# A change to a kernel

A Trainium2 kernel in Tile. Each change is traced through the code before it is run; then its result is given, and at the end why.

## The reference

~~~python
import numpy as np
import jax
import jax.numpy as jnp
def _softmax(x, axis=-1):
    return jax.nn.softmax(x, axis=axis)
def _gelu(x):
    return jax.nn.gelu(x, approximate=True)
def _silu(x):
    return jax.nn.silu(x)
def _sigmoid(x):
    return jax.nn.sigmoid(x)
def _layernorm(x, axis=-1, eps=1e-5):
    m = jnp.mean(x, axis=axis, keepdims=True)
    v = jnp.var(x, axis=axis, keepdims=True)
    return (x - m) / jnp.sqrt(v + eps)
def _scatter_add(tgt, idx, src, axis=0):
    return tgt.at[idx].add(src)
def _segment_sum(src, seg, n):
    return jax.ops.segment_sum(src, seg, n)
kernel_name = 'mk_adj_preln_d2_adj_512_87f22c'
def setup_inputs(seed: int = 0):
    np.random.seed(seed)
    _w = jnp.asarray
    def _rec_inputs():
        import jax
        import jax.numpy as jnp
        _gk = jax.random.key(seed)
        x = -0.0002928 + 1 * jax.random.normal(jax.random.fold_in(_gk, 1), (64, 256, 512), jnp.float32)
        _w = (1.0 + jnp.arange(256, dtype=jnp.float32)) ** -0.5
        _w = _w / _w.mean()
        _pij = jnp.clip(0.015625 * _w[:, None] * _w[None, :], 0.0, 1.0)
        _a = jax.random.uniform(jax.random.fold_in(_gk, 2), (64, 256, 256)) < _pij
        adj = _a
        return x, adj
    x, adj = _rec_inputs()
    def _L0_gnn_setup():
        import jax, jax.numpy as jnp
        import numpy as np
        QUERY_DIM = 512
        HEADS = 4
        DIM_HEAD = 64
        INNER = HEADS * DIM_HEAD
        B, N = (4, 2048)
        key = jax.random.key(seed)
        ks = jax.random.split(key, 6)
        s = 1.0 / np.sqrt(QUERY_DIM)
        x = jax.random.normal(ks[0], (B, N, QUERY_DIM), dtype=jnp.float32)
        adjacency_mask = jax.random.randint(ks[1], (B, N, N), 0, 2) > 0
        Wq = jax.random.normal(ks[2], (QUERY_DIM, INNER), dtype=jnp.float32) * s
        Wk = jax.random.normal(ks[3], (QUERY_DIM, INNER), dtype=jnp.float32) * s
        Wv = jax.random.normal(ks[4], (QUERY_DIM, INNER), dtype=jnp.float32) * s
        Wo = jax.random.normal(ks[5], (INNER, QUERY_DIM), dtype=jnp.float32) * (1.0 / np.sqrt(INNER))
        bo = jnp.zeros((QUERY_DIM,), dtype=jnp.float32)
        return {'x': x, 'adjacency_mask': adjacency_mask, 'Wq': Wq, 'Wk': Wk, 'Wv': Wv, 'Wo': Wo, 'bo': bo}
    _L0_gnn_all = _L0_gnn_setup()
    _L0_gnn_in = {k: v for k, v in _L0_gnn_all.items() if k in ('Wq', 'Wk', 'Wv', 'Wo', 'bo', )}
    del _L0_gnn_all
    def _L1_gnn_setup():
        import jax, jax.numpy as jnp
        import numpy as np
        EMB = 512
        HEADS = 8
        HEAD_DIM = 64
        INNER = HEADS * HEAD_DIM
        B, S = (2, 2048)
        SCALE = HEAD_DIM ** (-0.5)
        MIN_SCORE = -1000000000.0
        LN_EPS = 1e-05
        key = jax.random.key(seed)
        ks = jax.random.split(key, 6)
        x = jax.random.normal(ks[0], (B, S, EMB), dtype=jnp.float32)
        graph_mask = jax.random.uniform(ks[1], (B, S, S)) < 0.05
        gamma = jnp.ones((EMB,), jnp.float32)
        beta = jnp.zeros((EMB,), jnp.float32)
        w_qkv = jax.random.normal(ks[2], (3 * INNER, EMB), jnp.float32) * EMB ** (-0.5)
        w_out = jax.random.normal(ks[3], (EMB, INNER), jnp.float32) * INNER ** (-0.5)
        b_out = jnp.zeros((EMB,), jnp.float32)
        return {'x': x, 'graph_mask': graph_mask, 'gamma': gamma, 'beta': beta, 'w_qkv': w_qkv, 'w_out': w_out, 'b_out': b_out}
    _L1_gnn_all = _L1_gnn_setup()
    _L1_gnn_in = {k: v for k, v in _L1_gnn_all.items() if k in ('gamma', 'beta', 'w_qkv', 'w_out', 'b_out', )}
    del _L1_gnn_all
    return {
        "x": x,
        "adj": adj,
        "L0_gnn_Wq": _L0_gnn_in["Wq"],
        "L0_gnn_Wk": _L0_gnn_in["Wk"],
        "L0_gnn_Wv": _L0_gnn_in["Wv"],
        "L0_gnn_Wo": _L0_gnn_in["Wo"],
        "L0_gnn_bo": _L0_gnn_in["bo"],
        "L1_gnn_gamma": _L1_gnn_in["gamma"],
        "L1_gnn_beta": _L1_gnn_in["beta"],
        "L1_gnn_w_qkv": _L1_gnn_in["w_qkv"],
        "L1_gnn_w_out": _L1_gnn_in["w_out"],
        "L1_gnn_b_out": _L1_gnn_in["b_out"],
    }
def reference(x, adj, L0_gnn_Wq, L0_gnn_Wk, L0_gnn_Wv, L0_gnn_Wo, L0_gnn_bo, L1_gnn_gamma, L1_gnn_beta, L1_gnn_w_qkv, L1_gnn_w_out, L1_gnn_b_out):
    import jax
    import jax.numpy as jnp
    def _L0_gnn_ref(x, adjacency_mask, Wq, Wk, Wv, Wo, bo):
        import jax, jax.numpy as jnp
        import numpy as np
        QUERY_DIM = 512
        HEADS = 4
        DIM_HEAD = 64
        INNER = HEADS * DIM_HEAD
        B, N = (4, 2048)
        scale = DIM_HEAD ** (-0.5)
        def split_heads(t):
            b, n, _ = t.shape
            return t.reshape(b, n, HEADS, DIM_HEAD).transpose(0, 2, 1, 3)
        q = split_heads(x @ Wq)
        k = split_heads(x @ Wk)
        v = split_heads(x @ Wv)
        sim = jnp.einsum('bhid,bhjd->bhij', q, k) * scale
        neg = -jnp.finfo(sim.dtype).max
        sim = jnp.where(adjacency_mask[:, None, :, :], sim, neg)
        attn = jax.nn.softmax(sim, axis=-1)
        out = jnp.einsum('bhij,bhjd->bhid', attn, v)
        out = out.transpose(0, 2, 1, 3).reshape(x.shape[0], x.shape[1], INNER)
        return out @ Wo + bo
    def _L1_gnn_ref(x, graph_mask, gamma, beta, w_qkv, w_out, b_out):
        import jax, jax.numpy as jnp
        import numpy as np
        EMB = 512
        HEADS = 8
        HEAD_DIM = 64
        INNER = HEADS * HEAD_DIM
        B, S = (2, 2048)
        SCALE = HEAD_DIM ** (-0.5)
        MIN_SCORE = -1000000000.0
        LN_EPS = 1e-05
        bsz, seq_len, _ = x.shape
        mu = jnp.mean(x, axis=-1, keepdims=True)
        var = jnp.mean(jnp.square(x - mu), axis=-1, keepdims=True)
        h = (x - mu) * jax.lax.rsqrt(var + LN_EPS) * gamma + beta
        qkv = h @ w_qkv.T
        q, k, v = jnp.split(qkv, 3, axis=-1)
        q = q.reshape(bsz, seq_len, HEADS, HEAD_DIM)
        k = k.reshape(bsz, seq_len, HEADS, HEAD_DIM)
        v = v.reshape(bsz, seq_len, HEADS, HEAD_DIM)
        scores = jnp.einsum('bihd,bjhd->bhij', q, k) * SCALE
        eye = jnp.eye(seq_len, dtype=bool)[None]
        mask = graph_mask | eye
        scores = jnp.where(mask[:, None], scores, MIN_SCORE)
        probs = jax.nn.softmax(scores, axis=-1)
        out = jnp.einsum('bhij,bjhd->bihd', probs, v)
        out = out.reshape(bsz, seq_len, INNER)
        return out @ w_out.T + b_out
    h = jnp.maximum(_layernorm(x, axis=-1), 0.0)
    x = x + _L0_gnn_ref(h, adj, L0_gnn_Wq, L0_gnn_Wk, L0_gnn_Wv, L0_gnn_Wo, L0_gnn_bo)
    h = jnp.maximum(_layernorm(x, axis=-1), 0.0)
    x = x + _L1_gnn_ref(h, adj, L1_gnn_gamma, L1_gnn_beta, L1_gnn_w_qkv, L1_gnn_w_out, L1_gnn_b_out)
    return x
~~~

## The kernel

This version passes the check below.

~~~python
from contextlib import ExitStack
import concourse.bass as bass
import concourse.tile as tile
from concourse import mybir
from concourse.masks import make_identity
from concourse._compat import with_exitstack
FP = mybir.dt.float32
BF = mybir.dt.bfloat16
U8 = mybir.dt.uint8
I32 = mybir.dt.int32
AF = mybir.ActivationFunctionType
ALU = mybir.AluOpType
EPS = 1e-5
BIG = 1e30
SMAX = 3e38
LIMIT = 1e20
@with_exitstack
def general_path(
    ctx: ExitStack,
    tc: tile.TileContext,
    x: bass.AP,
    adj: bass.AP,
    wq: bass.AP,
    wk: bass.AP,
    wv: bass.AP,
    wo: bass.AP,
    bo: bass.AP,
    gamma: bass.AP,
    beta: bass.AP,
    w_qkv: bass.AP,
    w_out: bass.AP,
    b_out: bass.AP,
    out: bass.AP,
):
    nc = tc.nc
    P = 128
    B, N, D = x.shape
    DH = 64
    G = 2
    NIC = N // P
    NT = G * NIC
    T = G * N
    NC = D // P
    I0 = wq.shape[1]
    I1 = w_out.shape[1]
    PR0, PR1 = I0 // P, I1 // P
    SCALE = DH ** -0.5
    const = ctx.enter_context(tc.tile_pool(name="gconst", bufs=1))
    io = ctx.enter_context(tc.tile_pool(name="gio", bufs=1))
    act = ctx.enter_context(tc.tile_pool(name="gact", bufs=1))
    sm = ctx.enter_context(tc.tile_pool(name="gsm", bufs=2))
    stat = ctx.enter_context(tc.tile_pool(name="gstat", bufs=2))
    ps_sc = ctx.enter_context(tc.tile_pool(name="gps_sc", bufs=3, space=bass.MemoryType.PSUM))
    ps_pt = ctx.enter_context(tc.tile_pool(name="gps_pt", bufs=2, space=bass.MemoryType.PSUM))
    ps_mm = ctx.enter_context(tc.tile_pool(name="gps_mm", bufs=3, space=bass.MemoryType.PSUM))
    ident = const.tile([P, P], FP, name="ident")
    make_identity(nc, ident)
    offdiag = const.tile([P, NIC, N], FP, name="offdiag")
    nc.gpsimd.memset(offdiag, 1.0)
    for t in range(NIC):
        nc.gpsimd.tensor_scalar(
            offdiag[:, t, t * P:(t + 1) * P], ident, -1.0, 1.0, op0=ALU.mult, op1=ALU.add
        )
    mhalf = const.tile([P, NT], FP, name="mhalf")
    nc.gpsimd.memset(mhalf, -0.5)
    wqkv0 = const.tile([P, NC, 3, I0], FP, name="wqkv0")
    for k, w in enumerate((wq, wk, wv)):
        nc.scalar.dma_start(wqkv0[:, :, k, :], w.rearrange("(c p) o -> p c o", p=P))
    wo0 = const.tile([P, PR0, D], FP, name="wo0")
    nc.scalar.dma_start(wo0, wo.rearrange("(c p) o -> p c o", p=P))
    def row(v, name):
        t = const.tile([P, D], FP, name=name)
        nc.scalar.dma_start(t, bass.AP(tensor=v.tensor, offset=v.offset, ap=[[0, P], [1, D]]))
        return t
    bo_b = row(bo, "bo_b")
    bout_b = row(b_out, "bout_b")
    gb = const.tile([P, 2, NC], FP, name="gb")
    wqkv1 = const.tile([P, NC, 3 * I1], FP, name="wqkv1")
    wo1 = const.tile([P, PR1, D], FP, name="wo1")
    def late_weights():
        gbr = const.tile([2 * NC, P], FP, name="gbr")
        nc.scalar.dma_start(gbr[:NC], gamma.rearrange("(c p) -> c p", p=P))
        nc.scalar.dma_start(gbr[NC:], beta.rearrange("(c p) -> c p", p=P))
        pg = ps_mm.tile([P, 2, NC], FP, name="mm")
        nc.tensor.transpose(pg.rearrange("p a c -> p (a c)"), gbr, ident[:2 * NC, :2 * NC])
        nc.vector.tensor_copy(gb, pg)
        for src, dst in ((w_qkv, wqkv1), (w_out, wo1)):
            rows, nin = src.shape[0] // P, src.shape[1] // P
            for r0 in range(0, rows, 4):
                wr = act.tile([P, 4, src.shape[1]], FP, name="wr", tag=("h1", "oT1")[r0 // 4 % 2])
                nc.scalar.dma_start(wr, src[r0 * P:(r0 + 4) * P].rearrange("(r p) i -> p r i", p=P))
                for c in range(nin):
                    pw = ps_mm.tile([P, 4 * P], FP, name="mm")
                    for r in range(4):
                        nc.tensor.transpose(
                            pw[:, r * P:(r + 1) * P], wr[:, r, c * P:(c + 1) * P], ident
                        )
                    nc.vector.tensor_copy(dst[:, c, r0 * P:(r0 + 4) * P], pw)
    def moments(src, name):
        mv = stat.tile([P, NT, 2], FP, name=name)
        for t in range(NT):
            bs = stat.tile([P, 6], FP, name="bs")
            nc.vector.bn_stats(bs, src[:, t, :])
            nc.vector.bn_aggr(mv[:, t, :], bs)
        return mv
    def rsqrt(var, name):
        r = stat.tile([P, NT], FP, name=name)
        nc.gpsimd.tensor_tensor(r, var, mhalf, ALU.pow)
        return r
    def center_scale(dst, src, mv, r):
        for t in range(NT):
            nc.vector.tensor_scalar(
                dst[:, t, :], src[:, t, :], mv[:, t, 0:1], r[:, t:t + 1],
                op0=ALU.subtract, op1=ALU.mult,
            )
    def transposed(h, name, evacuate):
        hT = act.tile([P, NC, T], FP, name=name)
        for c in range(NC):
            ph = ps_mm.tile([P, T], FP, name="mm")
            for t in range(NT):
                nc.tensor.transpose(ph[:, t * P:(t + 1) * P], h[:, t, c * P:(c + 1) * P], ident)
            evacuate(hT[:, c, :], ph, c)
        return hT
    def project(hT, w, inner, lyr):
        pairs = inner // P
        qT = act.tile([P, pairs, T], FP, name=f"qT{lyr}")
        kT = act.tile([P, pairs, T], FP, name=f"kT{lyr}")
        v = act.tile([P, NT, inner], FP, name=f"v{lyr}")
        for pr in range(pairs):
            for k, dst in ((0, qT), (1, kT)):
                pp = ps_mm.tile([P, T], FP, name="mm")
                for c in range(NC):
                    nc.tensor.matmul(
                        pp, w(c, k)[:, pr * P:(pr + 1) * P], hT[:, c, :],
                        start=(c == 0), stop=(c == NC - 1),
                    )
                nc.scalar.copy(dst[:, pr, :], pp)
        for t in range(NT):
            pv = ps_mm.tile([P, T], FP, name="mm")
            for c in range(NC):
                nc.tensor.matmul(
                    pv[:, :inner], hT[:, c, t * P:(t + 1) * P], w(c, 2),
                    start=(c == 0), stop=(c == NC - 1),
                )
            nc.scalar.copy(v[:, t, :], pv[:, :inner])
        return qT, kT, v
    def probs(qT, kT, neg, g, pr):
        sc = [ps_sc.tile([P, NIC, N], FP, name="sc") for _ in range(2)]
        for ic in range(NIC):
            for e in range(2):
                rows = slice(e * DH, (e + 1) * DH)
                i0 = g * N + ic * P
                nc.tensor.matmul(
                    sc[e][:, ic, :], qT[rows, pr, i0:i0 + P], kT[rows, pr, g * N:(g + 1) * N],
                    start=True, stop=True,
                )
        pm = sm.tile([P, 2, NIC, N], FP, name="pm")
        st = stat.tile([P, 3, 2, NIC], FP, name="st")
        for e in range(2):
            for ic in range(NIC):
                nc.vector.tensor_tensor_reduce(
                    out=pm[:, e, ic, :], in0=sc[e][:, ic, :], in1=neg[:, g * NIC + ic, :],
                    scale=-SCALE, scalar=SMAX, op0=ALU.add, op1=ALU.min,
                    accum_out=st[:, 0, e, ic:ic + 1],
                )
                nc.scalar.activation(
                    pm[:, e, ic, :], pm[:, e, ic, :], AF.Exp,
                    bias=st[:, 0, e, ic:ic + 1], scale=-1.0,
                    accum_out=st[:, 1, e, ic:ic + 1],
                )
            nc.vector.reciprocal(st[:, 2, e, :], st[:, 1, e, :])
            for ic in range(NIC):
                nc.vector.tensor_scalar(
                    pm[:, e, ic, :], pm[:, e, ic, :], st[:, 2, e, ic:ic + 1], None, op0=ALU.mult
                )
        return pm
    def weigh(pm, v, oT, g, pr):
        pT = sm.tile([P, 2, NIC, N], FP, name="pT")
        for e in range(2):
            pp = ps_pt.tile([P, NIC, N], FP, name="pt")
            for jc in range(NIC):
                for ic in range(NIC):
                    nc.tensor.transpose(
                        pp[:, jc, ic * P:(ic + 1) * P], pm[:, e, ic, jc * P:(jc + 1) * P], ident
                    )
            nc.vector.tensor_copy(pT[:, e], pp)
        po = ps_mm.tile([P, T], FP, name="mm")
        for jc in range(NIC):
            for e in range(2):
                c0 = pr * P + e * DH
                nc.tensor.matmul(
                    po[e * DH:(e + 1) * DH, :N], v[:, g * NIC + jc, c0:c0 + DH], pT[:, e, jc, :],
                    start=(jc == 0), stop=(jc == NIC - 1),
                )
        nc.scalar.copy(oT[:, pr, g * N:(g + 1) * N], po[:, :N])
    def attend(qkv, neg, pairs, lyr):
        qT, kT, v = qkv
        oT = act.tile([P, pairs, T], FP, name=f"oT{lyr}")
        units = [(g, pr) for g in range(G) for pr in range(pairs)]
        pending = []
        for u in units:
            pending.append((probs(qT, kT, neg, *u), u))
            if len(pending) > 2:
                pm, w = pending.pop(0)
                weigh(pm, v, oT, *w)
        for pm, w in pending:
            weigh(pm, v, oT, *w)
        return oT
    def combine(oT, w, pairs, res):
        for t in range(NT):
            po = ps_mm.tile([P, T], FP, name="mm")
            for pr in range(pairs):
                nc.tensor.matmul(
                    po[:, :D], oT[:, pr, t * P:(t + 1) * P], w[:, pr, :],
                    start=(pr == 0), stop=(pr == pairs - 1),
                )
            nc.vector.tensor_tensor(res[:, t, :], po[:, :D], res[:, t, :], ALU.add)
    def prepare(xt, ad):
        n0 = io.tile([P, NT, N], FP, name="n0")
        nc.gpsimd.tensor_scalar(n0, ad, -1.0, BIG, op0=ALU.add, op1=ALU.mult)
        n1 = io.tile([P, NT, N], FP, name="n1")
        for g in range(G):
            nc.gpsimd.tensor_tensor(
                n1[:, g * NIC:(g + 1) * NIC, :], n0[:, g * NIC:(g + 1) * NIC, :], offdiag, ALU.mult
            )
        mv = moments(xt, "mv0")
        ve = stat.tile([P, NT], FP, name="ve0")
        nc.vector.tensor_scalar(ve, mv[:, :, 1], EPS, None, op0=ALU.add)
        h = act.tile([P, NT, D], FP, name="h0")
        center_scale(h, xt, mv, rsqrt(ve, "r0"))
        for t in range(NT):
            nc.gpsimd.tensor_tensor(xt[:, t, :], xt[:, t, :], bo_b, ALU.add)
        hT = transposed(
            h, "hT0", lambda d, p, c: nc.scalar.activation(d, p, AF.Relu)
        )
        qkv = project(hT, lambda c, k: wqkv0[:, c, k, :], I0, 0)
        return n0, n1, qkv
    def layer1_front(x1):
        mv = moments(x1, "mv1")
        ge = act.tile([P, NT, D], FP, name="h1")
        for t in range(NT):
            nc.vector.tensor_scalar(
                ge[:, t, :], x1[:, t, :], mv[:, t, 0:1], 0.0, op0=ALU.subtract, op1=ALU.max
            )
        mg = moments(ge, "mg")
        ve = stat.tile([P, NT], FP, name="ve1")
        nc.vector.tensor_scalar(ve, mv[:, :, 1], EPS, EPS, op0=ALU.add, op1=ALU.mult)
        nc.vector.tensor_tensor(ve, ve, mg[:, :, 1], ALU.add)
        center_scale(ge, ge, mg, rsqrt(ve, "r1"))
        for t in range(NT):
            nc.gpsimd.tensor_tensor(x1[:, t, :], x1[:, t, :], bout_b, ALU.add)
        return ge
    def layer1_project(ge):
        hT = transposed(
            ge, "hT1",
            lambda d, p, c: nc.vector.tensor_scalar(
                d, p, gb[:, 0, c:c + 1], gb[:, 1, c:c + 1], op0=ALU.mult, op1=ALU.add
            ),
        )
        return project(hT, lambda c, k: wqkv1[:, c, k * I1:(k + 1) * I1], I1, 1)
    late_weights()
    with tc.For_i(0, B, G) as first:
        graphs = bass.ds(first, G)
        xt = io.tile([P, NT, D], FP, name="xt")
        nc.sync.dma_start(xt, x[graphs].rearrange("g (t p) d -> p (g t) d", p=P))
        ad = io.tile([P, NT, N], U8, name="ad")
        nc.sync.dma_start(ad, adj[graphs].rearrange("g (t p) j -> p (g t) j", p=P))
        n0, n1, qkv0 = prepare(xt, ad)
        oT0 = attend(qkv0, n0, PR0, 0)
        combine(oT0, wo0, PR0, xt)
        qkv1 = layer1_project(layer1_front(xt))
        oT1 = attend(qkv1, n1, PR1, 1)
        combine(oT1, wo1, PR1, xt)
        nc.sync.dma_start(out[graphs].rearrange("g (t p) d -> p (g t) d", p=P), xt)
@with_exitstack
def fast_path(
    ctx: ExitStack,
    tc: tile.TileContext,
    x: bass.AP,
    adj: bass.AP,
    wq: bass.AP,
    wk: bass.AP,
    wv: bass.AP,
    wo: bass.AP,
    bo: bass.AP,
    gamma: bass.AP,
    beta: bass.AP,
    w_qkv: bass.AP,
    w_out: bass.AP,
    b_out: bass.AP,
    out: bass.AP,
    ident: bass.AP,
    extremes: bass.AP,
):
    nc = tc.nc
    P = 128
    B, N, D = x.shape
    DH = 64
    G = 2
    NSTEP = B // G
    NIC = N // P
    NT = G * NIC
    T = G * N
    NC = D // P
    I0 = wq.shape[1]
    I1 = w_out.shape[1]
    PR0, PR1 = I0 // P, I1 // P
    SCALE = DH ** -0.5
    const = ctx.enter_context(tc.tile_pool(name="const", bufs=1))
    io = ctx.enter_context(tc.tile_pool(name="io", bufs=2))
    act = ctx.enter_context(tc.tile_pool(name="act", bufs=1))
    sm = ctx.enter_context(tc.tile_pool(name="sm", bufs=2))
    stat = ctx.enter_context(tc.tile_pool(name="stat", bufs=4))
    dram = ctx.enter_context(tc.tile_pool(name="dram", bufs=2, space=bass.MemoryType.DRAM))
    ps_sc = ctx.enter_context(tc.tile_pool(name="ps_sc", bufs=4, space=bass.MemoryType.PSUM))
    ps_mm = ctx.enter_context(tc.tile_pool(name="ps_mm", bufs=1, space=bass.MemoryType.PSUM))
    ctx.enter_context(tc.manual_schedule(engines={mybir.EngineType.PE, mybir.EngineType.DVE, mybir.EngineType.Activation, mybir.EngineType.Pool}))
    banks, held = ["m0", "m1", "m2", "m3"], set()
    def mm_tile(shape, dt=FP, hold=False):
        tag = next(b for b in banks if b not in held)
        banks.remove(tag)
        banks.append(tag)
        if hold:
            held.add(tag)
        return ps_mm.tile(shape, dt, name="mm", tag=tag)
    identb = const.tile([P, P], BF, name="identb")
    nc.vector.tensor_copy(identb, ident)
    offdiag = const.tile([P, G, P], BF, name="offdiag")
    for g in range(G):
        nc.vector.tensor_scalar(offdiag[:, g, :], ident, -1.0, 1.0, op0=ALU.mult, op1=ALU.add)
    ones = const.tile([P, 32], FP, name="ones")
    nc.vector.memset(ones, 1.0)
    mhalf = const.tile([P, NT], FP, name="mhalf")
    nc.gpsimd.memset(mhalf, -0.5)
    NB = 7
    A_OF = {(0, 0): 0, (0, 1): 1, (1, 0): 2, (1, 1): 3}
    B_OF = ((0, 8, 7), (1, 3, 1))
    O_OF = ((0, 6, 5), (1, 3, 1))
    PRODUCT = {1: (0, 0), 2: (1, 1), 3: (6, 2), 4: (3, 6), 5: (2, 3), 6: (4, 4), 7: (5, 5)}
    def weight_sum(eng, w, i):
        n, a, b, op = (
            (5, 0, 2, ALU.subtract), (2, 2, 3, ALU.add), (4, 2, 0, ALU.subtract), (6, 1, 4, ALU.subtract),
        )[i]
        eng.tensor_tensor(w[:, n], w[:, a], w[:, b], op)
    def act_sums0(b, eng=nc.gpsimd):
        eng.tensor_tensor(b[:, 3], b[:, 7 if b.shape[1] > NB else 5], b[:, 0], ALU.subtract)
    def act_sums1(b, eng=nc.gpsimd):
        eng.tensor_tensor(b[:, 4], b[:, 2], b[:, 3], ALU.subtract)
        eng.tensor_tensor(b[:, 5], b[:, 2], b[:, 7 if b.shape[1] > NB else 5], ALU.subtract)
        eng.tensor_tensor(b[:, 6], b[:, 1], b[:, 4], ALU.subtract)
    H0, H1, HD = I0 // 2, I1 // 2, D // 2
    HC, HP0, HP1 = NC // 2, PR0 // 2, PR1 // 2
    wqk0 = const.tile([P, NB, HC, 2, H0], FP, name="wqk0")
    wv0 = const.tile([P, NC, I0], FP, name="wv0")
    wo0 = const.tile([P, NB, HP0, HD], FP, name="wo0")
    wqkv1 = const.tile([P, NB, HC, 3, H1], FP, name="wqkv1")
    wo1 = const.tile([P, NB, HP1, HD], FP, name="wo1")
    bo_b = const.tile([P, D], FP, name="bo_b")
    bout_b = const.tile([P, D], FP, name="bout_b")
    gb = const.tile([P, 2, NC], FP, name="gb")
    def first_weights():
        for i in range(2):
            for k, w in enumerate((wq, wk)):
                nc.sync.dma_start(
                    wqk0[:, 2 * i:2 * i + 2, :, k, :].rearrange("p j c o -> p (j c) o"),
                    w[:, i * H0:(i + 1) * H0].rearrange("(c p) o -> p c o", p=P),
                )
        nc.scalar.dma_start(wv0, wv.rearrange("(c p) o -> p c o", p=P))
        for i in range(2):
            nc.scalar.dma_start(
                wo0[:, 2 * i:2 * i + 2].rearrange("p j c o -> p (j c) o"),
                wo[:, i * HD:(i + 1) * HD].rearrange("(c p) o -> p c o", p=P),
            )
        for v, t in ((bo, bo_b), (b_out, bout_b)):
            nc.scalar.dma_start(t, bass.AP(tensor=v.tensor, offset=v.offset, ap=[[0, P], [1, D]]))
        gbr = sm.tile([2 * NC, P], FP, name="gbr", tag="inv", bufs=1)
        nc.scalar.dma_start(gbr[:NC], gamma.rearrange("(c p) -> c p", p=P))
        nc.scalar.dma_start(gbr[NC:], beta.rearrange("(c p) -> c p", p=P))
        return gbr
    def gamma_beta(gbr):
        pg = mm_tile([P, 2, NC])
        nc.tensor.transpose(pg.rearrange("p a c -> p (a c)"), gbr, ident[:2 * NC, :2 * NC])
        nc.vector.tensor_copy(gb, pg)
    def weight_loads():
        pair = act.tile([P, 2, 4, D], FP, name="wr", tag="oT1")
        blocks = [
            pair[:, 0], pair[:, 1],
            act.tile([P, 4, D], FP, name="wr", tag="v1"), io.tile([P, 4, D], FP, name="wr", tag="xt"),
        ]
        for n, wr in enumerate(blocks):
            src, r0 = (w_qkv, 4 * n) if n < 3 else (w_out, 0)
            nc.scalar.dma_start(wr, src[r0 * P:(r0 + 4) * P].rearrange("(r p) i -> p r i", p=P))
        return blocks
    def weight_block(wr, n, c):
        pw = mm_tile([P, 4 * P])
        for r in range(4):
            nc.tensor.transpose(pw[:, r * P:(r + 1) * P], wr[:, r, c * P:(c + 1) * P], ident)
        for i in range(2):
            blk = A_OF[i, c // HC]
            dst = wqkv1[:, blk, c % HC, n, :] if n < 3 else wo1[:, blk, c % HC, :]
            copy = nc.vector.tensor_copy if i == 0 and c % 2 == 0 else nc.scalar.copy
            copy(dst, pw[:, i * H1:(i + 1) * H1])
    S = [dict() for _ in range(NSTEP)]
    def load_h(s):
        h = act.tile([P, NT, D], FP, name="h")
        src = x[s * G:(s + 1) * G].rearrange("g (t p) d -> p (g t) d", p=P)
        if s == 0:
            for t in range(NT):
                nc.sync.dma_start(h[:, t, :], src[:, t, :])
        else:
            nc.sync.dma_start(h, src)
        ad = io.tile([P, NT, N], U8, name="ad", bufs=1)
        nc.sync.dma_start(ad, adj[s * G:(s + 1) * G].rearrange("g (t p) j -> p (g t) j", p=P))
        S[s].update(h=h, ad=ad)
    def load_x(s):
        xt = io.tile([P, NT, D], FP, name="xt")
        nc.sync.dma_start(xt, x[s * G:(s + 1) * G].rearrange("g (t p) d -> p (g t) d", p=P))
        S[s]["xt"] = xt
    def first_bias(s):
        xt = S[s]["xt"]
        for t in range(NT):
            nc.gpsimd.tensor_tensor(xt[:, t, :], xt[:, t, :], bo_b, ALU.add)
    def adjacency_cast(s):
        S[s]["adb"] = act.tile([P, NT, N], BF, name="adb", tag="ab")
        nc.gpsimd.tensor_copy(S[s]["adb"], S[s]["ad"])
    def neighbours(s, g):
        st = S[s]
        if g == 0:
            st["any"] = stat.tile([P, NT], BF, name="any_of", bufs=2)
        rows = slice(g * NIC, (g + 1) * NIC)
        nc.vector.tensor_reduce(
            st["any"][:, rows], st["ad"][:, rows], axis=mybir.AxisListType.X, op=ALU.max
        )
    def spread_neighbours(s):
        row = dram.tile([NT, P], BF, name="row")
        nc.sync.dma_start(row.rearrange("t p -> p t"), S[s]["any"])
        ne = S[s]["ne"] = act.tile([P, T], BF, name="ne")
        nc.sync.dma_start(ne, bass.AP(tensor=row.tensor, offset=row.offset, ap=[[0, P], [1, T]]))
    def adjacency_turn(s):
        adb = S[s]["adb"]
        pa = mm_tile([P, NIC, G, N], BF)
        for g in range(G):
            for kc in range(NIC):
                for ic in range(NIC):
                    nc.tensor.transpose(
                        pa[:, kc, g, ic * P:(ic + 1) * P],
                        adb[:, g * NIC + ic, kc * P:(kc + 1) * P], identb,
                    )
        S[s]["adT"] = act.tile([P, NIC, G, N], BF, name="adT", tag="ab")
        nc.scalar.copy(S[s]["adT"], pa)
    def masks(s):
        st = S[s]
        adT = st["adT"]
        n1 = st["n1"] = act.tile([P, NIC, G, N], BF, name="n1", bufs=3)
        n0 = st["n0"] = act.tile([P, NIC, G, N], BF, name="n0")
        nc.gpsimd.tensor_scalar(n1, adT, -1.0, BIG, op0=ALU.add, op1=ALU.mult)
        for kc in range(NIC):
            nc.gpsimd.tensor_tensor(
                n0[:, kc].rearrange("p g n -> p (g n)"),
                n1[:, kc].rearrange("p g n -> p (g n)"), st["ne"], ALU.mult,
            )
        for kc in range(NIC):
            v = n1[:, kc, :, kc * P:(kc + 1) * P]
            nc.gpsimd.tensor_tensor(v, v, offdiag, ALU.mult)
    def moments(mv, src, t):
        bs = stat.tile([P, 6], FP, name="bs", bufs=2)
        nc.vector.bn_stats(bs, src[:, t, :])
        nc.vector.bn_aggr(mv[:, t, 0:2], bs)
    def row_scales(s, var):
        st = S[s]
        st["r"] = stat.tile([P, NT], FP, name="r", bufs=2)
        st["mr"] = stat.tile([P, NT], FP, name="mr", bufs=2)
        nc.gpsimd.tensor_tensor(st["r"], var, mhalf, ALU.pow)
        nc.gpsimd.tensor_scalar(
            st["mr"], st["mean"][:, :, 0], -1.0, 0.0, op0=ALU.mult, op1=ALU.add
        )
        nc.gpsimd.tensor_tensor(st["mr"], st["mr"], st["r"], ALU.mult)
    def scale_row(s, t):
        h, r, mr = S[s]["h"], S[s]["r"][:, t:t + 1], S[s]["mr"][:, t:t + 1]
        if s == 0 and t % 2:
            nc.vector.tensor_scalar(h[:, t, :], h[:, t, :], r, mr, op0=ALU.mult, op1=ALU.add)
        else:
            nc.scalar.activation(h[:, t, :], h[:, t, :], AF.Identity, bias=mr, scale=r)
    def norm0(s, t):
        st = S[s]
        if t == 0:
            st["mean"] = stat.tile([P, NT, 2], FP, name="mv0", bufs=2)
        moments(st["mean"], st["h"], t)
        if t == NT - 1:
            ve = stat.tile([P, NT], FP, name="ve", bufs=2)
            nc.gpsimd.tensor_scalar(
                ve, st["mean"][:, :, 1], EPS, 1.0, op0=ALU.add, op1=ALU.mult
            )
            row_scales(s, ve)
    NORM1 = (2, 3, 0, 1)
    def norm1(s, k):
        st, x1, t = S[s], S[s]["xt"], NORM1[k]
        if k == 0:
            st["mv"] = stat.tile([P, NT, 3], FP, name="mv1", bufs=2)
            st["mean"] = stat.tile([P, NT, 2], FP, name="mg", bufs=2)
            st["h"] = act.tile([P, NT, D], FP, name="h")
        mv, h = st["mv"], st["h"]
        moments(mv, x1, t)
        nc.scalar.mul(mv[:, t, 2:3], mv[:, t, 0:1], -1.0)
        nc.scalar.activation(h[:, t, :], x1[:, t, :], AF.Relu, bias=mv[:, t, 2:3])
    def second_bias(s, t):
        x1 = S[s]["xt"]
        nc.gpsimd.tensor_tensor(x1[:, t, :], x1[:, t, :], bout_b, ALU.add)
    def norm1_rest(s, k):
        st, t = S[s], NORM1[k]
        mv, mg, h = st["mv"], st["mean"], st["h"]
        moments(mg, h, t)
        if k == NT - 1:
            ve = stat.tile([P, NT], FP, name="ve", bufs=2)
            nc.gpsimd.tensor_scalar(ve, mv[:, :, 1], EPS, EPS, op0=ALU.add, op1=ALU.mult)
            nc.gpsimd.tensor_tensor(ve, ve, mg[:, :, 1], ALU.add)
            row_scales(s, ve)
    def transpose_h(s, lyr, c):
        st = S[s]
        if c == 0:
            st["hT"] = act.tile([P, NB + 1, HC, N], FP, name="hT")
        ph = mm_tile([P, G, N])
        pv = ph.rearrange("p g n -> p (g n)")
        for t in range(NT):
            nc.tensor.transpose(pv[:, t * P:(t + 1) * P], st["h"][:, t, c * P:(c + 1) * P], ident)
        b0, b1, step = B_OF[c // HC]
        dst = st["hT"][:, b0:b1:step, c % HC, :]
        if lyr == 0:
            nc.scalar.activation(dst, ph, AF.Relu)
        else:
            nc.scalar.activation(
                dst, ph, AF.Identity, bias=gb[:, 1, c:c + 1], scale=gb[:, 0, c:c + 1]
            )
    def evacuate(n, bank, region):
        r11, r12, r21, r22 = region
        add = nc.vector.tensor_tensor
        if n == 1:
            nc.scalar.copy(r21, bank)
        elif n == 6:
            add(r21, bank, r21, ALU.add)
        elif n == 5:
            add(r22, bank, r21, ALU.add)
        elif n == 7:
            add(r22, bank, r22, ALU.add)
        elif n == 2:
            nc.scalar.copy(r11, bank)
        elif n == 3:
            add(r12, bank, r21, ALU.add)
        else:
            add(r21, bank, r21, ALU.add)
    def accumulate(n, bank, region, u, last):
        r11, r12, r21, r22 = region
        add = nc.vector.tensor_tensor
        if n == 1:
            nc.scalar.copy(u, bank)
        elif n == 6:
            add(u, bank, u, ALU.add)
        elif n in (5, 7):
            add(r22, bank, r22, ALU.add)
        elif n == 2:
            add(r11, bank, r11, ALU.add)
        elif n == 4:
            add(r21, bank, r21, ALU.add)
        else:
            add(r12, bank, r12, ALU.add)
        sums = SUM_U_LAST if last else SUM_U
        if n in sums:
            r = region[sums[n]]
            (nc.vector if last else nc.gpsimd).tensor_tensor(r, r, u, ALU.add)
    SUM_U = {7: 3, 3: 1, 4: 2}
    SUM_U_LAST = {6: 1, 7: 3, 4: 2}
    SHARED = {2: 1, 4: 7, 3: 5}
    def bank_of(st, key, n, width):
        if n not in SHARED:
            hold = n in SHARED.values()
            bank = mm_tile([P, 2, width], hold=hold)
            if hold:
                st[key, n] = bank, banks[-1]
            return bank, True
        bank, tag = st.pop((key, SHARED[n]))
        held.remove(tag)
        banks.remove(tag)
        banks.append(tag)
        return bank, False
    def project_qk(s, lyr, a, n):
        st = S[s]
        half, w = (PR0, PR1)[lyr] // 2, (wqk0, wqkv1)[lyr]
        if n == 1:
            for pr in (a, a + half):
                st["qk", lyr, pr] = sm.tile([P, 2, T], FP, name="qk", bufs=2)
        t0, t1 = st["qk", lyr, a], st["qk", lyr, a + half]
        bank, first = bank_of(st, ("qk", a), n, N)
        wa, ba = PRODUCT[n]
        for k in range(2):
            for c in range(HC):
                nc.tensor.matmul(
                    bank[:, k, :], w[:, wa, c, k, a * P:(a + 1) * P], st["hT"][:, ba, c, :],
                    start=first and (k, c) == (0, 0), stop=(k, c) == (1, HC - 1),
                    skip_group_check=True,
                )
        def rest():
            evacuate(n, bank, (t0[:, :, :N], t0[:, :, N:], t1[:, :, :N], t1[:, :, N:]))
            if lyr == 0 and n in (3, 4):
                t = t0 if n == 3 else t1
                nc.gpsimd.tensor_tensor(t[:, 0, :], t[:, 0, :], st["ne"], ALU.mult)
        return rest
    def token_rows(out_tile, width):
        return [
            out_tile[:, j * NIC:(j + 1) * NIC, i * width:(i + 1) * width]
            for i in range(2) for j in range(2)
        ]
    def project_v0(s, t):
        st = S[s]
        if t == 0:
            st["v0"] = act.tile([P, NT, I0], FP, name="v0")
        bank = mm_tile([P, I0])
        for c in range(NC):
            b0, _, step = B_OF[c // HC]
            i = t % NIC * P
            nc.tensor.matmul(
                bank, st["hT"][:, b0 + t // NIC * step, c % HC, i:i + P], wv0[:, c, :],
                start=(c == 0), stop=(c == NC - 1),
            )
        return lambda: nc.scalar.copy(st["v0"][:, t, :], bank)
    def project_v1(s, n):
        st = S[s]
        if n == 1:
            st["v1"] = act.tile([P, NT, I1], FP, name="v1")
        bank, first = bank_of(st, "v", n, H1)
        wa, ba = PRODUCT[n]
        for t in range(NIC):
            for c in range(HC):
                nc.tensor.matmul(
                    bank[:, t, :], st["hT"][:, ba, c, t * P:(t + 1) * P], wqkv1[:, wa, c, 2, :],
                    start=first and (t, c) == (0, 0), stop=(t, c) == (NIC - 1, HC - 1),
                    skip_group_check=True,
                )
        return lambda: evacuate(n, bank, token_rows(st["v1"], H1))
    def combine(s, lyr, n):
        st = S[s]
        if n == 1:
            st["u"] = sm.tile([P, NIC, HD], FP, name="u", bufs=1)
        oT, w, half = st[f"oT{lyr}"], (wo0, wo1)[lyr], (HP0, HP1)[lyr]
        bank, first = bank_of(st, "c", n, HD)
        wa, ba = PRODUCT[n]
        for t in range(NIC):
            for c in range(half):
                nc.tensor.matmul(
                    bank[:, t, :], oT[:, ba, c, t * P:(t + 1) * P], w[:, wa, c, :],
                    start=first and (t, c) == (0, 0), stop=(t, c) == (NIC - 1, half - 1),
                    skip_group_check=True,
                )
        last = (s, lyr) == (NSTEP - 1, 1)
        return lambda: accumulate(n, bank, token_rows(st["xt"], HD), st["u"], last)
    def store_block(s, i, j):
        rows, cols = slice(j * NIC, (j + 1) * NIC), slice(i * HD, (i + 1) * HD)
        nc.sync.dma_start(
            out[s * G + j, :, cols].rearrange("(t p) d -> p t d", p=P), S[s]["xt"][:, rows, cols]
        )
    def store(s):
        nc.sync.dma_start(
            out[s * G:(s + 1) * G].rearrange("g (t p) d -> p (g t) d", p=P), S[s]["xt"]
        )
    units = [0]
    def scores(s, lyr, pr):
        st = S[s]
        qk = st.pop(("qk", lyr, pr))
        sc = [[ps_sc.tile([P, NIC, N], FP, name="sc") for e in range(2)] for g in range(G)]
        for g in range(G):
            for kc in range(NIC):
                for e in range(2):
                    rows = slice(e * DH, (e + 1) * DH)
                    k0 = g * N + kc * P
                    nc.tensor.matmul(
                        sc[g][e][:, kc, :], qk[rows, 1, k0:k0 + P],
                        qk[rows, 0, g * N:(g + 1) * N], start=True, stop=True,
                    )
        p = [sm.tile([P, G, NIC, N], FP, name="p", bufs=4) for _ in range(2)]
        pd = sm.tile([P, 2, G, N], FP, name="pd", bufs=1)
        st["sc", lyr, pr], st["p", lyr, pr] = sc, (p, pd)
    def mask_scores(s, lyr, pr, g):
        st = S[s]
        sc, (p, pd), neg = st["sc", lyr, pr][g], st["p", lyr, pr], st[f"n{lyr}"]
        for e in range(2):
            nc.vector.tensor_tensor(p[e][:, g], sc[e], neg[:, :, g, :], ALU.add)
    def exponentials(s, lyr, pr, g):
        p, pd = S[s]["p", lyr, pr]
        for e in range(2):
            nc.scalar.activation(p[e][:, g], p[e][:, g], AF.Exp, scale=SCALE)
    def engine_of(s, lyr, pr):
        return nc.vector if (s, lyr) == (NSTEP - 1, 1) and pr in (1, 3) else nc.gpsimd
    def key_halves(s, lyr, pr, e):
        p, pd = S[s]["p", lyr, pr]
        engine_of(s, lyr, pr).tensor_tensor(pd[:, e], p[e][:, :, 0, :], p[e][:, :, 1, :], ALU.add)
    def weigh(s, lyr, pr, first):
        st = S[s]
        p, pd = st.pop(("p", lyr, pr))
        po = ps_sc.tile([P, G, N], FP, name="sc")
        for g in range(G):
            for kc in range(NIC):
                for r0 in range(0, P, 32):
                    nc.tensor.matmul(
                        po[r0:r0 + 32, g, :],
                        st[f"v{lyr}"][:, g * NIC + kc, pr * P + r0:pr * P + r0 + 32],
                        p[r0 // DH][:, g, kc, :], start=(kc == 0), stop=(kc == NIC - 1),
                    )
        if lyr == 0:
            if first:
                st["oT0"] = act.tile([P, NB, HP0, N], FP, name="oT0")
        elif first:
            st["oT1"] = act.tile([P, NB, HP1, N], FP, name="oT1")
        half = (HP0, HP1)[lyr]
        b0, b1, step = O_OF[pr // half]
        dst = st[f"oT{lyr}"][:, b0:b1:step, pr % half, :]
        nc.scalar.copy(dst, po)
        sums = mm_tile([P, N])
        for g in range(G):
            for e in range(2):
                r0 = 32 * (2 * g + e)
                nc.tensor.matmul(
                    sums[r0:r0 + 32, :], ones, pd[:, e, g, :], start=True, stop=True
                )
        st["dst", lyr, pr] = dst, sums
    def invert(s, lyr, pr):
        st = S[s]
        dst, sums = st["dst", lyr, pr]
        inv = sm.tile([P, N], FP, name="inv", bufs=1)
        for i in range(2):
            nc.vector.reciprocal(inv[:, i * P:(i + 1) * P], sums[:, i * P:(i + 1) * P])
        nc.vector.tensor_tensor_reduce(
            out=sums, in0=sums, in1=inv, scale=1.0, scalar=0.0, op0=ALU.add, op1=ALU.max,
            accum_out=extremes[:, units[0]:units[0] + 1],
        )
        units[0] += 1
        invb = sm.tile([P, G, N], FP, name="invb", bufs=1)
        for g in range(G):
            for e in range(2):
                r0 = 32 * (2 * g + e)
                for d0 in range(e * DH, (e + 1) * DH, 32):
                    queue = nc.scalar if d0 % DH and (s, lyr, pr) == (NSTEP - 1, 1, 3) else nc.sync
                    queue.dma_start(invb[d0:d0 + 32, g, :], inv[r0:r0 + 32, :])
        st["dst", lyr, pr] = dst, invb
    def normalise(s, lyr, pr):
        dst, invb = S[s].pop(("dst", lyr, pr))
        engine_of(s, lyr, pr).tensor_tensor(dst, dst, invb, ALU.mult)
    PERIOD = 6.2
    LAST = 0.001
    events = []
    def at(period, place, fn, *args):
        events.append((period * PERIOD + place, len(events), fn, args))
    def at_dense(period, place, length, fn, *args):
        rest = []
        at(period, place, lambda: rest.append(fn(*args)))
        at(period, place + length - LAST, lambda: rest[0]())
    def at_set(period, place, order, fn, *args):
        for i, n in enumerate(order):
            at_dense(period, place + i / 7, 1 / 7, fn, *args, n)
    SET = (1, 6, 5, 2, 7, 3, 4)
    SETC = (1, 5, 2, 6, 7, 3, 4)
    SETC0 = (1, 6, 5, 2, 7, 3, 4)
    def visit(period, w, prev, cur):
        w -= 0.0003
        if 0 <= prev[0] < NSTEP:
            at(period, w, weigh, *prev)
            last = prev[:2] == (NSTEP - 1, 1)
            at(period, w + (0.05 if last and prev[2] in (1, 3) else 0), invert, *prev[:3])
            at(period, w + (0.63 if prev[1:3] == (1, 1) else 0.55), normalise, *prev[:3])
        if 0 <= cur[0] < NSTEP:
            at(period, w, scores, *cur)
            at(period, w, mask_scores, *cur, 0)
            at(period, w + 0.05, exponentials, *cur, 0)
            at(period, w + 1 / 7, mask_scores, *cur, 1)
            at(period, w + 0.18, exponentials, *cur, 1)
            at(period, w + 0.2, key_halves, *cur, 0)
            at(period, w + 0.3, key_halves, *cur, 1)
    AT_C0, AT_Q0, AT_V0, AT_H1, AT_C1 = 3.0, 3.64, 4.64, 5.2, 5.201
    for s in range(-1, NSTEP):
        p = s
        if s >= 0:
            visit(p, 0.0, (s + 1, 0, 0, True), (s + 1, 0, 1))
            visit(p, 1.0, (s + 1, 0, 1, False), (s, 1, 0))
        visit(p, 2.0, (s, 1, 0, True), (s, 1, 2))
        visit(p, 3.0, (s, 1, 2, False), (s, 1, 1))
        visit(p, AT_Q0, (s, 1, 1, False), (s, 1, 3))
        if s >= 0:
            visit(p, AT_V0, (s, 1, 3, False), (s + 2, 0, 0))
    visit(-2, AT_V0, (-1, 0, 0, True), (0, 0, 0))
    visit(-2, AT_H1, (0, 0, 0, True), (0, 0, 1))
    visit(-2, AT_H1 + 0.67, (0, 0, 1, False), (-1, 0, 0))
    visit(-1, 2.3, (-1, 0, 0, False), (1, 0, 0))
    for s in range(NSTEP):
        p = s - 2
        if s == 1:
            p -= 3.93 / PERIOD
        at(p - 1 if s != 1 else -2, 5.7 if s != 1 else 3.2, load_h, s)
        at(p, (2.9, 2.4)[s] if s < 2 else 0.2, adjacency_cast, s)
        for t in range(NT):
            at(p, 0.5 + 0.4 * t if s != 1 else 1.8 + 0.2 * t, norm0, s, t)
            at(p, 2.3 + 0.1 * t if s != 1 else 2.6 + 0.1 * t, scale_row, s, t)
        for g in range(G):
            at(p, (1.8, 2.7)[s] if s < 2 else 0.58 + 0.14 * g, neighbours, s, g)
        at(p, (1.81, 2.71)[s] if s < 2 else 0.75, spread_neighbours, s)
        at(p, (3.146, 3.584)[s] if s < 2 else 2.2, adjacency_turn, s)
        at(p, (3.3, 3.727)[s] if s < 2 else 2.75, masks, s)
        for c in range(NC):
            at(p, AT_C0 + 0.001 * c, transpose_h, s, 0, c)
        at(p, AT_C0 + 0.1, lambda s=s: act_sums0(S[s]["hT"]))
        at(p, AT_C0 + (0.2 if s < 2 else 0.35), lambda s=s: act_sums1(S[s]["hT"]))
        at_set(p, AT_Q0 if s != 1 else 3.3, SET, project_qk, s, 0, 0)
        for t in range(NT):
            at_dense(p, AT_V0 + 0.14 * t, 0.14, project_v0, s, t)
        p = s - 1
        if s == 0:
            p -= 2.23 / PERIOD
        at(p, 1.0 if s else 0.0, load_x, s)
        at(p, 1.8 if s else 0.8, first_bias, s)
        place = 1.75 if s else 2.48
        at(p, place, lambda s=s: act_sums0(S[s]["oT0"]))
        at(p, place + 0.01, lambda s=s: act_sums1(S[s]["oT0"]))
        for i, n in enumerate(SETC0):
            at_dense(p, AT_C0 + 0.14 + i / 14, 1 / 14, combine, s, 0, n)
        for t in range(NT):
            at(p, (3.8, 3.82, 3.94, 3.96)[t], norm1, s, t)
            at(p, (4.08, 4.1, 4.22, 4.24)[t], norm1_rest, s, t)
            at(p, 4.0 + 0.08 * t, second_bias, s, t)
            at(p, 4.6 + 0.1 * t, scale_row, s, t)
        for c in range(NC):
            at(p, AT_H1 + 0.0001 * c, transpose_h, s, 1, c)
        at(p, AT_C1 + 0.15, lambda s=s: act_sums0(S[s]["hT"]))
        at(p, AT_C1 + 0.5, lambda s=s: act_sums1(S[s]["hT"]))
        p = s
        at_set(p, 0.0, SET, project_qk, s, 1, 0)
        at_set(p, 1.0, SET, project_v1, s)
        at_set(p, 2.0, SET, project_qk, s, 1, 1)
        at(p, 4.55, lambda s=s: act_sums0(S[s]["oT1"], engine_of(s, 1, 1)))
        if s < NSTEP - 1:
            at(p, AT_C1 + 0.1, lambda s=s: act_sums1(S[s]["oT1"]))
            at_set(p, AT_C1, SETC, combine, s, 1)
            at(p, 6.3, store, s)
        else:
            at(p, AT_C1 + 0.4, lambda s=s: act_sums1(S[s]["oT1"], nc.vector))
            at_set(p, AT_C1, (1, 5, 2, 3, 6, 7, 4), combine, s, 1)
            for n, (i, j) in enumerate(((0, 0), (0, 1), (1, 1), (1, 0))):
                at(p, AT_C1 + (3, 6, 6, 7)[n] / 7, store_block, s, i, j)
    gbr, blocks = [], []
    at(-3, 5.71, lambda: gbr.append(first_weights()))
    for i in range(4):
        at(-2, 2.75, weight_sum, nc.vector, wqk0, i)
        at(-2, AT_V0, weight_sum, nc.vector, wo0, i)
    at(-2, 3.5, lambda: blocks.extend(weight_loads()))
    at(-2, AT_V0 + 0.2, lambda: gamma_beta(gbr[0]))
    for i in range(16):
        place = 3.3 - 3.93 + 1 / 7 - 0.0005 if i < 4 else 0.2 + 0.07 * i if i < 8 else 1.34 + 0.1 * (i - 8)
        at(-1, place, lambda i=i: weight_block(blocks[i // 4], i // 4, i % 4))
    for i in range(4):
        at(-1, 0.1 + 0.01 * i, weight_sum, nc.vector, wqkv1[:, :, :, 0, :], i)
        at(-1, 1.0 + 0.01 * i, weight_sum, nc.vector, wqkv1[:, :, :, 1, :], i)
        at(0, 0.2 + i / 7, weight_sum, nc.vector, wqkv1[:, :, :, 2, :], i)
        at(0, 1.3 + 0.5 * i, weight_sum, nc.gpsimd, wo1, i)
    for _, _, fn, args in sorted(events, key=lambda e: e[:2]):
        fn(*args)
def kernel_body(tc, *args):
    nc = tc.nc
    B, N, _ = args[0].shape
    P = 128
    with tc.tile_pool(name="guard", bufs=1) as guard:
        extremes = guard.tile([P, B // 2 * 6], FP, name="extremes")
        ident = guard.tile([P, P], FP, name="ident")
        make_identity(nc, ident)
        fast_path(tc, *args, ident, extremes)
        safe = guard.tile([1, 1], I32, name="safe")
        with tc.tile_pool(name="gps", bufs=1, space=bass.MemoryType.PSUM) as ps:
            top = guard.tile([P, 1], FP, name="top")
            nc.vector.tensor_reduce(top, extremes, axis=mybir.AxisListType.X, op=ALU.max)
            row = ps.tile([1, P], FP, name="row")
            nc.tensor.transpose(row, top, ident)
            all_top = guard.tile([1, 1], FP, name="all_top")
            nc.vector.tensor_reduce(all_top, row, axis=mybir.AxisListType.X, op=ALU.max)
            nc.vector.tensor_scalar(safe, all_top, LIMIT, None, op0=ALU.is_le)
        flag = nc.values_load(safe[0:1, 0:1], min_val=0, max_val=1, skip_runtime_bounds_check_because="a comparison gives 0 or 1")
        with tc.If(flag < 1):
            general_path(tc, *args)
_INS = ['x', 'adj', 'L0_gnn_Wq', 'L0_gnn_Wk', 'L0_gnn_Wv', 'L0_gnn_Wo', 'L0_gnn_bo',
        'L1_gnn_gamma', 'L1_gnn_beta', 'L1_gnn_w_qkv', 'L1_gnn_w_out', 'L1_gnn_b_out']
_OUTS = [((64, 256, 512), 'float32')]
def kernel(**inputs):
    import numpy as _np
    import concourse.bacc as _bacc
    import concourse.tile as _tile
    from concourse import mybir as _mybir
    from concourse.bass_utils import run_bass_kernel_spmd as _run
    nc = _bacc.Bacc("TRN2", target_bir_lowering=False, num_devices=1)
    arrays, args = {}, []
    for name in _INS:
        a = _np.ascontiguousarray(inputs[name])
        arrays[f"in_{name}_dram"] = a
        args.append(nc.dram_tensor(f"in_{name}_dram", a.shape, _mybir.dt.from_np(a.dtype), kind="ExternalInput").ap())
    for i, (shape, dtype) in enumerate(_OUTS):
        dt = _mybir.dt.from_np(_np.dtype(dtype))
        args.append(nc.dram_tensor(f"out_{i}_dram", shape, dt, kind="ExternalOutput").ap())
    with _tile.TileContext(nc) as tc:
        kernel_body(tc, *args)
    r = _run(nc, [arrays], core_ids=[0])
    got = tuple(r.results[0][f"out_{i}_dram"] for i in range(len(_OUTS)))
    return got[0]
~~~

## The check

Each version is built for the chip and then run in the instruction-level simulator with its race detector on. The run must end, and the outputs must be finite and agree with the reference within bounds. A version can fail by a data race, a semaphore race, a deadlock, NaN or inf, wrong values, a read of memory that it has not written, or a refusal by the build. The simulator fills memory that was never written with NaN and refuses most reads of bytes that still belong to an earlier tile. Tile gives a tile its slot at its first write; tiles of one tag take their slots in the order in which the code first writes them, while other ready work may be reordered; a deadlock over slots is found when the kernel is built.

## Change 1, to the kernel above

~~~diff
--- before.py
+++ after.py
@@ -770,7 +770,7 @@
             at(period, w, mask_scores, *cur, 0)
             at(period, w + 0.05, exponentials, *cur, 0)
             at(period, w + 1 / 7, mask_scores, *cur, 1)
-            at(period, w + 0.18, exponentials, *cur, 1)
+            at(period, w + 0.22, exponentials, *cur, 1)
             at(period, w + 0.2, key_halves, *cur, 0)
             at(period, w + 0.3, key_halves, *cur, 1)
     AT_C0, AT_Q0, AT_V0, AT_H1, AT_C1 = 3.0, 3.64, 4.64, 5.2, 5.201
@@ -820,9 +820,9 @@
         for i, n in enumerate(SETC0):
             at_dense(p, AT_C0 + 0.14 + i / 14, 1 / 14, combine, s, 0, n)
         for t in range(NT):
-            at(p, (3.8, 3.82, 3.94, 3.96)[t], norm1, s, t)
-            at(p, (4.08, 4.1, 4.22, 4.24)[t], norm1_rest, s, t)
-            at(p, 4.0 + 0.08 * t, second_bias, s, t)
+            at(p, (3.79, 3.8, 3.93, 3.94)[t], norm1, s, t)
+            at(p, (4.075, 4.22, 4.23, 4.36)[t], norm1_rest, s, t)
+            at(p, AT_V0 + 0.01 * t, second_bias, s, t)
             at(p, 4.6 + 0.1 * t, scale_row, s, t)
         for c in range(NC):
             at(p, AT_H1 + 0.0001 * c, transpose_h, s, 1, c)
~~~

### Trace

1. Hunks.
 - Hunk 1, in `visit`: the event `exponentials(..., 1)` moves from `w + 0.18` to `w + 0.22`. It touches tile `p` (tag `p`, 4 slots), read and written on ScalarE.
 - Hunk 2a: `norm1` places become 3.79, 3.8, 3.93, 3.94 (tiles `mv1`, `mg`, `h`, `xt`).
 - Hunk 2b: `norm1_rest` places become 4.075, 4.22, 4.23, 4.36 (`mg`, `ve`, `r`, `mr`).
 - Hunk 2c: `second_bias` moves from 4.0–4.24 to 4.64–4.67 (`xt`, GpSimd).
 - No shape, tag, pool or new operand changes.

2. Order in hunk 1. Events are emitted by `sorted(events, key=lambda e: e[:2])`, so place decides program order. Within one visit: `mask_scores` g=0 at w, `exponentials` g=0 at w+0.05, `mask_scores` g=1 at w+0.143, `key_halves` e=0 at w+0.2, `exponentials` g=1 at w+0.22, `key_halves` e=1 at w+0.3. Before the change both exponentials preceded both halves.
 Question: does `key_halves` e=0 need g=1? It runs `pd[:, e] = p[e][:, :, 0, :] + p[e][:, :, 1, :]`; the second index `:` spans both graphs. So p[0][:, 1] is read as masked scores, before its Exp. Tile derives dependencies from program order: the later Exp waits for this read, so this is ordered and not a race. The bytes were written by `mask_scores` g=1, so they are not unwritten either.

3. What the values become. `weigh` is emitted a visit later, so `po` uses true exponentials, while `sums` rows 64–95 (r0 = 32*(2*1+0)) hold sums of raw masked scores for graph 1, head e=0. In layer 0, a query with neighbours has about 250 keys at -1e30, giving a sum near -2.5e32, finite; its reciprocal is near -4e-33, still a normal fp32. The normalised head is then almost 0 instead of an average of v.
 Graph 1 and head e=0 of every pair are damaged in every step.

4. A query without neighbours. `n0 = n1 * ne` gives -1e30*0 = 0, and q is multiplied by `ne` = 0 (`project_qk`, n in 3 and 4), so its scores are exactly 0. Formerly Exp made 1 and the sum was 256. Now `pd` is 0 and `sums` is 0.
 Do such queries occur? The expected degree is about 4*w_i; the mean of (1+i)^-0.5 is about 0.12, so w_255 is about 0.52 and the degree about 2.1. The chance of no neighbour is about 0.12 there, so a graph of 256 nodes has many of them. `nc.vector.reciprocal(inv..., sums...)` therefore divides by zero: inf in the first unit (0, 0, 0).

5. Where the inf goes. `normalise` forms dst * inf, which is ±inf. `act_sums0` and `act_sums1` on `oT0` take differences, and `combine` multiplies by weights of both signs, so inf - inf gives NaN in `xt`. The layer norm spreads it along the rows, and `store` puts it in `out`.

6. Does the guard rescue this? `extremes` takes the max of sums+inv; negative sums near -1e32 escape it, but +inf does not. `all_top` is inf or NaN, `is_le LIMIT` gives 0, and `general_path` runs and rewrites `out`. Step 3's finite wrong values would thereby be replaced too. What remains is the inf and NaN already produced on the way, unless the simulator lets them through; the printed lines do not settle that.

7. Hunk 2a. Combine of layer 0 ends at 3.14+0.5-0.001 = 3.639, before 3.79. The `h` slot (one buffer) is last read by `transpose_h` layer 0 at 3.003 of the same period. Closed by those places.

8. Hunk 2b. The last `norm1` is at 3.94, before the first rest at 4.075. `row_scales` comes with k=3 at 4.36, before `scale_row` at 4.6. `ve`, `r`, `mr` rotate in two slots, and the other step's `scale_row` at 2.3–2.6 is done. Closed.

9. Hunk 2c. `norm1` reads unbiased `xt` by 3.94; the bias is added at 4.64–4.67; the next writer is layer 1's combine in the following period at 5.201. `first_bias` is earlier. For s=0 the whole group shifts by the same 2.23. Closed.

10. Weighing. Certain on every schedule: `key_halves` e=0 precedes Exp of graph 1, and an isolated query makes a reciprocal of zero. No cycle of waits or race appears. Forecast: inf, then NaN, arises in the fast path first. A correct end through the fallback, or plain wrong values, is the smaller possibility.

Verdict before the run: it produces NaN or inf (chance of passing: 17 in 100).

### Result

The version produced NaN or inf.

~~~text
NonfiniteError: inv_383 has 640 nonfinite elements, 1.953125%
~~~

## Trying a fix

Steps 2 and 4 found this. `inv_383` is the reciprocal output `inv`, [128, 256]: 32768 elements, of which 640 are 1.953125%. With 32 identical rows, 640 likely means 20 isolated queries. `key_halves` e=0 must follow graph 1's Exp, which can keep its new place.

~~~diff
--- before.py
+++ after.py
@@ -772,5 +772,5 @@
             at(period, w + 1 / 7, mask_scores, *cur, 1)
             at(period, w + 0.22, exponentials, *cur, 1)
-            at(period, w + 0.2, key_halves, *cur, 0)
+            at(period, w + 0.24, key_halves, *cur, 0)
             at(period, w + 0.3, key_halves, *cur, 1)
     AT_C0, AT_Q0, AT_V0, AT_H1, AT_C1 = 3.0, 3.64, 4.64, 5.2, 5.201
~~~

At `w + 0.24` the e=0 sum follows both exponentials and still precedes e=1 at `w + 0.3`. The nearest next visit is 0.56 later, so `pd` is complete before `weigh`, and no tile or slot is added. An isolated query again sums to 256. The moved layer norm and bias events keep their producers and consumers in order, for step 0 too. The remaining risk is a fault that the early stop hid. Chance of passing: 93 in 100.

The patched version passed the check.

The run confirms that `w + 0.24` cures the fault: the e=0 sum now reads finished exponentials of both graphs, and the check is untouched (the patched version was not run on a chip). It gives up only the earlier place of that sum. Moving `exponentials, *cur, 1` back below `w + 0.2` would also serve, but takes back that line of the change. The norm and bias moves passed together and were not tested singly.

## Why change 1 failed

The rule that decides: Tile takes its dependencies from program order, and `sorted(events, key=lambda e: e[:2])` makes that order from the places. A read placed before the write it needs is therefore ordered and still wrong. Before the change, 0.18 against 0.2 was all that protected the e=0 sum.

On a chip the fast path would compute the same wrong sums. An inf in `extremes` should send the run to `general_path`, which rewrites `out`. Whether the final output would survive is not run.

The trace in hindsight. The forecast was right. Steps 2 and 4 decided it and hold.

Step 6's doubt, whether the simulator lets the inf through to the fallback, is settled: it stops at `inv`. Step 4's choice of unit (0, 0, 0) as first is likely from the order of the events but not confirmed, since the message does not name the unit. Steps 7 to 9 cleared the norm and bias moves; the patched version keeps them unchanged and passes.

To carry over. When a change moves one event's place in a schedule sorted by place, compare it with the place of every event that reads or writes the same tile, and check whether a consumer's slice spans both halves that separate events produce.
